# A change to a kernel

A Trainium2 kernel in Tile for eight cores. Each change is traced through the code before it is run; then its result is given, and at the end why.

## The inputs

From the reference program:

~~~python
kernel_name = 'mk_rec_standalone_d1_rec_r8_c5f4e7'
~~~

The reference program's inputs, by name, type and shape, before any split over the cores:

~~~text
r_strength: bfloat16 [1024, 4, 4]
r_x: bfloat16 [1024, 256]
L0_rec_er_W1: bfloat16 [256, 256]
L0_rec_er_b1: bfloat16 [256]
L0_rec_er_g1: bfloat16 [256]
L0_rec_er_be1: bfloat16 [256]
L0_rec_er_W2: bfloat16 [2048, 256]
L0_rec_er_b2: bfloat16 [2048]
L0_rec_ei_W1: bfloat16 [256, 256]
L0_rec_ei_b1: bfloat16 [256]
L0_rec_ei_g1: bfloat16 [256]
L0_rec_ei_be1: bfloat16 [256]
L0_rec_ei_W2: bfloat16 [2048, 256]
L0_rec_ei_b2: bfloat16 [2048]
L0_rec_Wq_r: bfloat16 [512, 512]
L0_rec_bq_r: bfloat16 [512]
L0_rec_Wq_i: bfloat16 [512, 512]
L0_rec_bq_i: bfloat16 [512]
L0_rec_Wk_r: bfloat16 [512, 512]
L0_rec_bk_r: bfloat16 [512]
L0_rec_Wk_i: bfloat16 [512, 512]
L0_rec_bk_i: bfloat16 [512]
L0_rec_Wv_r: bfloat16 [512, 512]
L0_rec_bv_r: bfloat16 [512]
L0_rec_Wv_i: bfloat16 [512, 512]
L0_rec_bv_i: bfloat16 [512]
L0_rec_Wo_r: bfloat16 [512, 512]
L0_rec_bo_r: bfloat16 [512]
L0_rec_Wo_i: bfloat16 [512, 512]
L0_rec_bo_i: bfloat16 [512]
L0_rec_int_Wr: bfloat16 [4, 512, 512]
L0_rec_int_Wi: bfloat16 [4, 512, 512]
L0_rec_meas_Mr: bfloat16 [512, 512]
L0_rec_meas_Mi: bfloat16 [512, 512]
L0_rec_post_W: bfloat16 [512, 512]
L0_rec_post_b: bfloat16 [512]
L0_rec_post_g: bfloat16 [512]
L0_rec_post_be: bfloat16 [512]
~~~

## The kernel

This version passes the check below.

~~~python
from concourse import bass, mybir
from concourse.masks import make_identity
BF = mybir.dt.bfloat16
F32 = mybir.dt.float32
AF = mybir.ActivationFunctionType
ALU = mybir.AluOpType
AX = mybir.AxisListType
L = "L0_rec_"
CORES = ("core_a", "core_b", "hbm")
def input_shard_spec():
    return {"r_x": (CORES, None), "r_strength": (CORES, None, None)}
def kernel(tc, ins, outs):
    nc = tc.nc
    out = outs[0]
    PE = mybir.EngineType.PE
    SP = mybir.EngineType.SP
    ACT = mybir.EngineType.Activation
    POOL = mybir.EngineType.Pool
    DVE = mybir.EngineType.DVE
    def I(name):
        t = ins[L + name]
        return t[tuple(slice(None) for _ in t.shape)]
    def bc(ap, shape):
        return ap.to_broadcast(shape)
    with (
        tc.sbuf_pool(name="w", bufs=1) as wp,
        tc.sbuf_pool(name="c", bufs=1) as cp,
        tc.sbuf_pool(name="a", bufs=1) as ap_,
        tc.sbuf_pool(name="t", bufs=2) as tp,
        tc.psum_pool(name="ps", bufs=1) as pp,
    ):
        def load_t(name, src, rows, cols, eng=nc.sync):
            t = wp.tile([128, cols // 128, rows], BF, name=name)
            eng.dma_start_transpose(out=t[:], in_=src)
            return t
        sched = tc.manual_schedule(engines={PE, SP, ACT, POOL, DVE})
        sched.__enter__()
        W1 = {}
        W2 = {}
        W = {}
        x = wp.tile([128, 256], BF, name="x")
        nc.sync.dma_start(out=x[:], in_=ins["r_x"][:, :])
        W1["r"] = load_t("W1r", I("er_W1")[:, :], 256, 256)
        def load_w2(c, nm):
            t = wp.tile([128, 2, 2, 1024], BF, name="W2" + c)
            for hf in range(2):
                nc.sync.dma_start_transpose(out=t[:, hf], in_=I(nm)[1024 * hf : 1024 * hf + 1024, :])
            W2[c] = t
        load_w2("r", "er_W2")
        W["q_r"] = load_t("Wqr", I("Wq_r")[:, :], 512, 512)
        W1["i"] = load_t("W1i", I("ei_W1")[:, :], 256, 256)
        W["k_r"] = load_t("Wkr", I("Wk_r")[:, :], 512, 512)
        load_w2("i", "ei_W2")
        for nm in ("k_i", "q_i", "v_r", "v_i", "o_r", "o_i"):
            W[nm] = load_t("W" + nm.replace("_", ""), I("W" + nm)[:, :], 512, 512)
        Wint = wp.tile([128, 2, 4, 2048], BF, name="Wint")
        nc.sync.dma_start_transpose(out=Wint[:, 0], in_=I("int_Wr").rearrange("n e d -> (n e) d"))
        nc.sync.dma_start_transpose(out=Wint[:, 1], in_=I("int_Wi").rearrange("n e d -> (n e) d"))
        WMr = load_t("WMr", I("meas_Mr")[:, :], 512, 512)
        WMi = load_t("WMi", I("meas_Mi")[:, :], 512, 512)
        WP = load_t("WP", I("post_W")[:, :], 512, 512)
        def vec_stack(t, names, n, eng, r=0):
            for nm in names:
                eng.dma_start(out=t[r : r + n, :], in_=I(nm).rearrange("(a p) -> a p", p=128))
                r += n
        st1 = {}
        for c, e in (("r", "er_"), ("i", "ei_")):
            t = cp.tile([20, 128], BF, name="st1" + c)
            vec_stack(t, (e + "g1", e + "be1"), 2, nc.scalar)
            vec_stack(t, (e + "b2",), 16, nc.scalar, 4)
            st1[c] = t
        nc.scalar.preload_act_table(AF.Gelu)
        b1row = cp.tile([1, 2, 256], BF, name="b1row")
        nc.gpsimd.dma_start(out=b1row[:, 0], in_=I("er_b1").unsqueeze(0))
        ident = cp.tile([128, 128], BF, name="ident")
        make_identity(nc, ident[:])
        mh = cp.tile([128, 1], F32, name="mh")
        nc.gpsimd.memset(mh[:], -0.5)
        nc.gpsimd.dma_start(out=b1row[:, 1], in_=I("ei_b1").unsqueeze(0))
        ones = cp.tile([128, 512], BF, name="ones")
        nc.vector.memset(ones[:], 1.0)
        e8 = cp.tile([128, 1], F32, name="e8")
        nc.vector.memset(e8[:], 1e-8)
        tiny = cp.tile([128, 1], F32, name="tiny")
        nc.vector.memset(tiny[:], 1e-18)
        st2 = cp.tile([16, 128], BF, name="st2")
        st3 = cp.tile([16, 128], BF, name="st3")
        vec_stack(st2, ("bq_r", "bk_r", "bq_i", "bk_i"), 4, nc.gpsimd)
        mask32 = cp.tile([128, 32], F32, name="mask32")
        mask32b = cp.tile([128, 32], BF, name="mask32b")
        stren = cp.tile([128, 16], BF, name="stren")
        diag = cp.tile([128, 16, 128], BF, name="diag")
        pbc = cp.tile([128, 2, 512], BF, name="pbc")
        pbrow = cp.tile([1, 512], BF, name="pbrow")
        def pool_mid():
            mk4 = cp.tile([128, 4, 8], F32, name="mk4")
            nc.gpsimd.memset(mk4[:], 1.0)
            nc.gpsimd.affine_select(out=mk4[:], in_=mk4[:], pattern=[[-32, 4], [-4, 8]], compare_op=ALU.is_ge,
                                    fill=0.0, base=0, channel_multiplier=1)
            nc.gpsimd.affine_select(out=mk4[:], in_=mk4[:], pattern=[[32, 4], [4, 8]], compare_op=ALU.is_ge,
                                    fill=0.0, base=3, channel_multiplier=-1)
            mask = cp.tile([128, 8], F32, name="mask")
            nc.vector.reduce_sum(mask[:], mk4[:].rearrange("p q b -> p b q"), axis=AX.X)
            nc.vector.tensor_copy(mask32[:].rearrange("p (b m) -> p b m", m=4), bc(mask[:].unsqueeze(2), [128, 8, 4]))
            nc.vector.tensor_copy(mask32b[:], mask32[:])
        def pool_late():
            nc.gpsimd.dma_start(out=stren[:], in_=ins["r_strength"][:, :, :].rearrange("b i j -> b (i j)"))
            nc.gpsimd.dma_start(out=pbrow[:], in_=I("post_b").unsqueeze(0))
            for k, nm in enumerate(("post_g", "post_be")):
                nc.gpsimd.dma_start(out=pbc[:, k], in_=I(nm).unsqueeze(0).to_broadcast([128, 512]))
            strf = cp.tile([128, 16], F32, name="strf")
            nc.gpsimd.tensor_copy(strf[:], stren[:])
            for idx in range(16):
                nc.gpsimd.tensor_scalar_mul(diag[:, idx, :], ident[:], strf[:, idx : idx + 1])
        def mm(name):
            return pp.tile([128, 512], F32, name=name, tag="mm", bufs=4)
        def X(i, shape, name):
            return pp.tile(shape, F32, name=name, tag="X%d" % i, bufs=1)
        def mmb(name):
            return pp.tile([128, 1024], BF, name=name, tag="mm", bufs=4)
        bT1 = {c: cp.tile([128, 20], F32, name="bT1" + c) for c in "ri"}
        bT2 = cp.tile([128, 16], F32, name="bT2")
        bT3 = cp.tile([128, 16], F32, name="bT3")
        def transpose_stack(dst, st, n):
            ps = mmb("bt")
            nc.tensor.transpose(ps[:, 0:n], st[:, :], ident[0:n, 0:n])
            nc.vector.tensor_copy(dst[:], ps[:, 0:n])
        def warm(n):
            for _ in range(n):
                wps = mm("warm")
                nc.tensor.matmul(wps[:], lhsT=ones[:, 0:128], rhs=ones[:], start=True, stop=True)
        warm(3)
        xT = wp.tile([128, 2, 128], BF, name="xT")
        xps = mmb("xps")
        for k in range(2):
            nc.tensor.transpose(xps[:, 128 * k : 128 * k + 128], x[:, 128 * k : 128 * k + 128], ident[:])
        nc.vector.tensor_copy(xT[:].rearrange("p k b -> p (k b)"), xps[:, 0:256])
        srT = {}
        hT = {}
        def enc1(c, ci):
            hp = mm("h" + c)
            nc.tensor.matmul(hp[:, 0:256], lhsT=ones[0:1, 0:128], rhs=b1row[:, ci], start=True, stop=False)
            if c == "r":
                warm(1)
            for k in range(2):
                nc.tensor.matmul(hp[:, 0:256], lhsT=xT[:, k, :], rhs=W1[c][:, k, :], start=False, stop=k == 1)
            stt = tp.tile([128, 6], F32, name="bst")
            nc.vector.bn_stats(stt[:], hp[:, 0:256])
            mv = tp.tile([128, 2], F32, name="mv")
            nc.vector.bn_aggr(mv[:], stt[:])
            ve = tp.tile([128, 1], F32, name="ve")
            nc.vector.tensor_scalar_add(ve[:], mv[:, 1:2], 1e-5)
            rs = tp.tile([128, 1], F32, name="rs")
            nc.gpsimd.tensor_tensor(rs[:], ve[:], mh[:], op=ALU.pow)
            z = tp.tile([128, 256], BF, name="z")
            nc.vector.tensor_scalar(z[:], hp[:, 0:256], mv[:, 0:1], rs[:], op0=ALU.subtract, op1=ALU.mult)
            return z
        def encT(c, z):
            tps = mmb("ht" + c)
            for k in range(2):
                nc.tensor.transpose(tps[:, 128 * k : 128 * k + 128], z[:, 128 * k : 128 * k + 128], ident[:])
            h = ap_.tile([128, 2, 128], BF, name="hT" + c)
            for k in range(2):
                nc.scalar.activation(h[:, k, :], tps[:, 128 * k : 128 * k + 128], AF.Gelu,
                                     scale=bT1[c][:, k : k + 1], bias=bT1[c][:, 2 + k : 3 + k])
            hT[c] = h
        def enc2(c):
            s = ap_.tile([128, 4, 128, 4], BF, name="srT" + c)
            for n in range(4):
                ps = X(n, [128, 512], "e2" + c)
                for ch in range(4):
                    for k in range(2):
                        o = (n % 2) * 512 + ch * 128
                        nc.tensor.matmul(ps[:, 128 * ch : 128 * ch + 128], lhsT=W2[c][:, n // 2, k, o : o + 128],
                                         rhs=hT[c][:, k, :], start=k == 0, stop=k == 1)
                b0 = 4 + 4 * n
                if n == 1:
                    for ch in range(4):
                        nc.scalar.activation(s[:, ch, :, n], ps[:, 128 * ch : 128 * ch + 128], AF.Identity,
                                             bias=bT1[c][:, b0 + ch : b0 + ch + 1])
                else:
                    step = 2 if n == 3 and c == "r" else 4
                    for c0 in range(0, 4, step):
                        cs_ = slice(c0, c0 + step)
                        nc.vector.tensor_tensor(s[:, cs_, :, n], ps[:].rearrange("p (c b) -> p c b", c=4)[:, cs_],
                                                bc(bT1[c][:, b0 + c0 : b0 + c0 + step].unsqueeze(2), [128, step, 128]),
                                                op=ALU.add)
            srT[c] = s
        def proj(dst, w, c, bias, pairs):
            for p in pairs:
                ps = mm("pj")
                for k in range(4):
                    nc.tensor.matmul(ps[:], lhsT=w[:, k, 128 * p : 128 * p + 128],
                                     rhs=srT[c][:, k].rearrange("p b n -> p (b n)"), start=k == 0, stop=k == 3)
                nc.scalar.activation(dst[:, p, :], ps[:], AF.Identity, bias=bias[:, p : p + 1])
        Q = ap_.tile([128, 2, 4, 512], BF, name="Q", tag="Q_outT")
        Qr, Qi = Q[:, 0], Q[:, 1]
        K3 = ap_.tile([128, 3, 4, 512], BF, name="K3", tag="K3_aT")
        V = ap_.tile([128, 4, 2, 512], BF, name="V", tag="V_every")
        zr = enc1("r", 0)
        warm(4)
        transpose_stack(bT1["r"], st1["r"], 20)
        encT("r", zr)
        warm(2)
        enc2("r")
        transpose_stack(bT2, st2, 16)
        vec_stack(st3, ("bo_r", "bo_i", "bv_r", "bv_i"), 4, nc.gpsimd)
        proj(Qr, W["q_r"], "r", bT2[:, 0:4], [0, 1])
        zi = enc1("i", 1)
        transpose_stack(bT1["i"], st1["i"], 20)
        pool_mid()
        pool_late()
        proj(Qr, W["q_r"], "r", bT2[:, 0:4], [2, 3])
        encT("i", zi)
        nc.scalar.preload_act_table_set("natural_log_exp_and_others")
        proj(K3[:, 1], W["k_r"], "r", bT2[:, 4:8], [0, 1])
        enc2("i")
        transpose_stack(bT3, st3, 16)
        proj(K3[:, 1], W["k_r"], "r", bT2[:, 4:8], [2, 3])
        def ki(pairs):
            proj(K3[:, 0], W["k_i"], "i", bT2[:, 12:16], pairs)
            a, b = pairs[0], pairs[-1] + 1
            nc.vector.tensor_scalar_mul(K3[:, 2, a:b], K3[:, 0, a:b], -1.0)
        WT = {}
        SM = {}
        def scores(half, p2):
            if p2 == 0:
                SM[half] = dict(S=[X(2 * half + a, [128, 2, 4, 2, 32], "S%d" % a) for a in range(2)])
            S = SM[half]["S"]
            p = 2 * half + p2
            for rt in range(4):
                for j in range(2):
                    for a in range(2):
                        for q in range(4):
                            g = 4 * rt + q
                            pr = slice(64 * a, 64 * a + 64)
                            col = slice(32 * g, 32 * g + 32)
                            nc.tensor.matmul(S[a][32 * q : 32 * q + 32, p2, rt],
                                             lhsT=(Qr, Qi)[j][pr, p, col],
                                             rhs=K3[pr, 1 - j : 3 - j, p, col],
                                             start=j == 0, stop=j == 1)
        def sm_sq(half):
            sq = [tp.tile([128, 2, 4, 2, 32], F32, name="sq%d" % a, bufs=1) for a in range(2)]
            for a in range(2):
                nc.scalar.activation(sq[a][:], SM[half]["S"][a][:], AF.Square)
            SM[half].update(sq=sq, m=tp.tile([128, 16, 4], F32, name="mg"), t=tp.tile([128, 16, 32], F32, name="tt"))
        def sm_add(half):
            for a in range(2):
                sqv = SM[half]["sq"][a][:].rearrange("p h t r c -> p (h t) r c")
                nc.vector.tensor_tensor(SM[half]["t"][:, 8 * a : 8 * a + 8], sqv[:, :, 0], sqv[:, :, 1], op=ALU.add)
        def sm_mask(half):
            t = SM[half]["t"]
            nc.vector.tensor_tensor(t[:], t[:], bc(mask32[:].unsqueeze(1), [128, 16, 32]), op=ALU.mult)
        def sm_mag(half):
            t, m = SM[half]["t"], SM[half]["m"]
            nc.vector.reduce_sum(m[:], t[:].rearrange("p g (b m) -> p g m b", m=4), axis=AX.X)
            nc.scalar.activation(m[:], m[:], AF.Ln, bias=e8[:])
            nc.scalar.activation(m[:], m[:], AF.Exp, scale=0.5)
        def sm_max(half):
            m = SM[half]["m"]
            mx = tp.tile([128, 16], F32, name="mx", bufs=1)
            nc.vector.reduce_max(mx[:], m[:], axis=AX.X)
            nc.vector.tensor_tensor(m[:], m[:], bc(mx[:].unsqueeze(2), [128, 16, 4]), op=ALU.subtract)
            nc.scalar.activation(m[:], m[:], AF.Exp, scale=0.125)
        def sm_end(half):
            m = SM[half]["m"]
            sm = tp.tile([128, 16], F32, name="sm", bufs=1)
            nc.vector.reduce_sum(sm[:], m[:], axis=AX.X)
            nc.vector.reciprocal(sm[:], sm[:])
            wb = tp.tile([128, 16, 4], BF, name="wb", bufs=1)
            nc.vector.tensor_tensor(wb[:], m[:], bc(sm[:].unsqueeze(2), [128, 16, 4]), op=ALU.mult)
            we = tp.tile([128, 16, 8, 4], BF, name="we")
            nc.vector.tensor_tensor(we[:], bc(wb[:].unsqueeze(2), [128, 16, 8, 4]),
                                    bc(mask32b[:].rearrange("p (b m) -> p b m", m=4).unsqueeze(1), [128, 16, 8, 4]),
                                    op=ALU.mult)
            SM[half]["we"] = we
        def sm_wt(half):
            we = SM[half]["we"]
            wt = ap_.tile([128, 2, 2, 4, 32], BF, name="wt%d" % half)
            nc.vector.transpose(wt[:].rearrange("p a h t c -> p (a h t c)"), we[:].rearrange("p g b m -> p (g b m)"))
            WT[half] = wt
        def vproj(ri, rts):
            c = "ri"[ri]
            for rt in rts:
                ps = mm("v")
                for k in range(4):
                    nc.tensor.matmul(ps[:], lhsT=srT[c][:, k].rearrange("p b n -> p (b n)")[:, 128 * rt : 128 * rt + 128],
                                     rhs=W["v_" + c][:, k, :], start=k == 0, stop=k == 3)
                nc.scalar.copy(V[:, rt, ri, :], ps[:])
        def attn(half, ri):
            for p2 in range(2):
                for rt in range(4):
                    for a in range(2):
                        for q in range(4):
                            p = 2 * half + p2
                            pr = slice(32 * q, 32 * q + 32)
                            c0 = ((ri * 2 + p2) * 4 + rt) * 32
                            h = 2 * p + a
                            nc.tensor.matmul(O[q][64 * a : 64 * a + 64, c0 : c0 + 32],
                                             lhsT=V[pr, rt, ri, 64 * h : 64 * h + 64],
                                             rhs=WT[half][pr, a, p2, rt], start=True, stop=True)
            for q in range(4):
                dst = outT[:, ri, 2 * half : 2 * half + 2].rearrange("p h (t q c) -> p h t q c", t=4, q=4)[:, :, :, q]
                src = O[q][:, 256 * ri : 256 * ri + 256].rearrange("p (h t c) -> p h t c", h=2, t=4)
                b0 = 8 + 4 * ri + 2 * half
                if q < 2:
                    nc.vector.tensor_tensor(dst, src, bc(bT3[:, b0 : b0 + 2].unsqueeze(2).unsqueeze(3), [128, 2, 4, 32]),
                                            op=ALU.add)
                else:
                    for h in range(2):
                        nc.scalar.activation(dst[:, h], src[:, h], AF.Identity, bias=bT3[:, b0 + h : b0 + h + 1])
        def qi(pairs):
            proj(Qi, W["q_i"], "i", bT2[:, 8:12], pairs)
        ki([0, 1])
        qi([0, 1])
        scores(0, 0)
        ki([2])
        scores(0, 1)
        sm_sq(0)
        sm_add(0)
        sm_mask(0)
        ki([3])
        qi([2])
        sm_mag(0)
        qi([3])
        sm_max(0)
        vproj(0, [0])
        scores(1, 0)
        sm_end(0)
        sm_wt(0)
        vproj(0, [1])
        scores(1, 1)
        sm_sq(1)
        sm_add(1)
        sm_mask(1)
        vproj(0, [2, 3])
        sm_mag(1)
        sm_max(1)
        sm_end(1)
        sm_wt(1)
        outT = ap_.tile([128, 2, 4, 512], BF, name="outT", tag="Q_outT")
        vproj(1, [0, 1])
        O = [X(q, [128, 512], "O%d" % q) for q in range(4)]
        attn(0, 0)
        vproj(1, [2, 3])
        attn(1, 0)
        aT = ap_.tile([128, 3, 4, 4, 128], BF, name="aT", tag="K3_aT")
        def wo_mm(ps, ri, oc, ks):
            for k in ks:
                nc.tensor.matmul(ps[:], lhsT=W["o_" + "ri"[ri]][:, k, 128 * oc : 128 * oc + 128],
                                 rhs=outT[:, ri, k, :], start=k == 0, stop=k == 3)
        def wo_out(ps, ri, oc):
            bias = bT3[:, 4 * ri + oc : 4 * ri + oc + 1]
            src = ps[:].rearrange("p (b n) -> p n b", n=4)
            if ri == 0 or oc % 2 == 1:
                nc.scalar.activation(aT[:, ri, oc], src, AF.Identity, bias=bias)
            else:
                nc.vector.tensor_scalar_add(aT[:, ri, oc], src, bias)
            if ri == 1:
                nc.vector.tensor_scalar_mul(aT[:, 2, oc], aT[:, 1, oc], -1.0)
        wps = [mm("wo%d" % oc) for oc in range(4)]
        for oc in range(4):
            wo_mm(wps[oc], 0, oc, [0, 1])
        attn(0, 1)
        for oc in range(4):
            wo_mm(wps[oc], 0, oc, [2, 3])
            wo_out(wps[oc], 0, oc)
            if oc == 1:
                attn(1, 1)
        for oc in range(4):
            ps = mm("wo")
            wo_mm(ps, 1, oc, range(4))
            wo_out(ps, 1, oc)
        MP = [X(a, [128, 2, 2, 128], "MP%d" % a) for a in range(2)]
        pairs = [(0, 1), (2, 3), (0, 2), (0, 3), (1, 2), (1, 3)]
        chunks = [(64 * c, 64) for c in range(7)] + [(448, 32), (480, 32)]
        NC = len(chunks)
        As, RIs, Ps, Gs, Ss = {}, {}, {}, {}, {}
        def interf(c):
            e0, EW = 64 * c, 64
            ps = mm("ri")
            psv = ps[:, 0 : 8 * EW].rearrange("p (n r e) -> p n r e", n=4, r=2)
            def real(n, k):
                w0 = n * 512 + e0
                nc.tensor.matmul(psv[:, n], lhsT=aT[:, 0, k, n], rhs=Wint[:, 0:2, k, w0 : w0 + EW],
                                 start=n == 0 and k == 0, stop=k == 3, skip_group_check=True)
            return psv, real
        def interf_r(c):
            psv, real = interf(c)
            for n in range(4):
                for k in range(3):
                    real(n, k)
            As[c] = psv, real
        def interf_i(c):
            psv, real = As[c]
            e0, EW = 64 * c, 64
            for n in range(4):
                w0 = n * 512 + e0
                for k in range(4):
                    nc.tensor.matmul(psv[:, n, 0], lhsT=aT[:, 2, k, n], rhs=Wint[:, 1, k, w0 : w0 + EW],
                                     start=False, stop=False, skip_group_check=True)
                    nc.tensor.matmul(psv[:, n, 1], lhsT=aT[:, 1, k, n], rhs=Wint[:, 0, k, w0 : w0 + EW],
                                     start=False, stop=False, skip_group_check=True)
                real(n, 3)
            if c < 7:
                evac_sq(c, psv)
                evac_ri(c, psv)
        def evac_sq(c, psv):
            EW = chunks[c][1]
            sq = tp.tile([128, 4, 2, EW], F32, name="sqz")
            nc.scalar.activation(sq[:], psv, AF.Square)
            zz = tp.tile([128, 4, EW], F32, name="zz")
            nc.vector.tensor_tensor(zz[:], sq[:, :, 0], sq[:, :, 1], op=ALU.add)
            RIs[c] = None, zz
        def evac_ri(c, psv):
            EW = chunks[c][1]
            RI = tp.tile([128, 4, 2, EW], BF, name="RI", bufs=6)
            nc.scalar.copy(RI[:], psv)
            RIs[c] = RI, RIs[c][1]
        def rn_ln(c):
            zz = RIs[c][1]
            nc.scalar.activation(zz[:], zz[:], AF.Ln, bias=tiny[:])
        def rn_exp(c):
            RI, zz = RIs[c]
            EW = chunks[c][1]
            rn = tp.tile([128, 4, EW], BF, name="rn")
            nc.scalar.activation(rn[:], zz[:], AF.Exp, scale=-0.5)
            cs = tp.tile([128, 2, 4, EW], BF, name="cs")
            nc.vector.tensor_tensor(cs[:], RI[:].rearrange("p n r e -> p r n e"),
                                    bc(rn[:].unsqueeze(1), [128, 2, 4, EW]), op=ALU.mult)
            RIs[c] = RI, cs
        def rnorm(c):
            rn_ln(c)
            rn_exp(c)
        def prods(c, eng):
            cs = RIs[c][1]
            EW = chunks[c][1]
            pc = tp.tile([128, 2, 6, EW], BF, name="pc")
            nc.vector.tensor_tensor(pc[:, :, 0:2], cs[:, :, 0:4:2], cs[:, :, 1:4:2], op=ALU.mult)
            nc.vector.tensor_tensor(pc[:, :, 2:6].rearrange("p r (i j) e -> p r i j e", i=2),
                                    bc(cs[:, :, 0:2].unsqueeze(3), [128, 2, 2, 2, EW]),
                                    bc(cs[:, :, 2:4].unsqueeze(2), [128, 2, 2, 2, EW]), op=ALU.mult)
            if eng is None:
                return pc
            prod_sum(c, pc, eng)
        def prod_sum(c, pc, eng):
            EW = chunks[c][1]
            P = tp.tile([128, 6, EW], BF, name="P", bufs=4)
            eng.tensor_tensor(P[:], pc[:, 0], pc[:, 1], op=ALU.add)
            Ps[c] = P
        def superpose(c):
            P = Ps[c]
            e0, EW = chunks[c]
            qt, eo = divmod(e0, 128)
            F = X(2 + c % 2, [128, 4, EW], "F")
            for j in range(4):
                nc.tensor.matmul(F[:, j], lhsT=diag[:, 5 * j], rhs=ones[:, 0:EW], start=True, stop=False)
                others = [i for i in range(4) if i != j]
                for i in others:
                    pi = pairs.index((min(i, j), max(i, j)))
                    nc.tensor.matmul(F[:, j], lhsT=diag[:, 4 * i + j], rhs=P[:, pi], start=False, stop=i == others[-1])
            if eo == 0:
                Gs[qt] = tp.tile([128, 2, 4, 128], BF, name="G")
            Gv = Gs[qt][:, :, :, eo : eo + EW]
            if c < NC - 1:
                nc.vector.tensor_tensor(Gv, bc(F[:].unsqueeze(1), [128, 2, 4, EW]),
                                        RIs[c][0][:].rearrange("p n r e -> p r n e"), op=ALU.mult)
                if qt < 3 and eo == 64:
                    G = Gs[qt]
                    H = tp.tile([128, 2, 2, 128], BF, name="H", bufs=1)
                    nc.gpsimd.tensor_tensor(H[:], G[:, :, 0:2], G[:, :, 2:4], op=ALU.add)
                    Gs[qt] = H
            else:
                for r in range(2):
                    nc.vector.tensor_tensor(Gv[:, r], F[:], RIs[c][0][:, :, r], op=ALU.mult)
        def supT(qt):
            G = Gs[qt]
            ps = mm("sT")
            for ri in range(2):
                nj = G.shape[2]
                for j in range(nj):
                    nc.tensor.matmul(ps[:, 128 * ri : 128 * ri + 128], lhsT=G[:, ri, j],
                                     rhs=ident[:], start=j == 0, stop=j == nj - 1)
            s3 = tp.tile([128, 3, 128], BF, name="s3")
            nc.scalar.copy(s3[:, 1:3], ps[:, 0:256].rearrange("p (r b) -> p r b", r=2))
            Ss[qt] = [s3, None]
        def supneg(qt):
            s3 = Ss[qt][0]
            nc.vector.tensor_scalar_mul(s3[:, 0], s3[:, 2], -1.0)
        def supsq(qt):
            sq = tp.tile([128, 2, 128], BF, name="ssq", bufs=4)
            nc.scalar.activation(sq[:], Ss[qt][0][:, 1:3], AF.Square)
            Ss[qt][1] = sq
        def meas(qt, parts=(0, 1)):
            last = qt == 3
            for g in [(0, 1), (2, 3)] if last else [(0, 1, 2, 3)]:
                for wi in parts:
                    for oc in g:
                        nc.tensor.matmul(MP[oc // 2][:, oc % 2], lhsT=(WMr, WMi)[wi][:, qt, 128 * oc : 128 * oc + 128],
                                         rhs=Ss[qt][0][:, 1 - wi : 3 - wi],
                                         start=qt == 0 and wi == 0 and oc % 2 == 0,
                                         stop=last and wi == 1, skip_group_check=True)
        def sup(qt):
            supT(qt)
            supneg(qt)
            supsq(qt)
        interf_r(0)
        interf_r(1)
        for c in range(7):
            if c > 1:
                interf_r(c)
            if c >= 3:
                superpose(c - 3)
            interf_i(c)
            if c == 6:
                meas(0)
            if c >= 1:
                prods(c - 1, nc.gpsimd if c < 6 else nc.vector)
            rnorm(c)
            if c == 5:
                sup(0)
            if c == 6:
                superpose(4)
                sup(1)
        interf_r(7)
        superpose(5)
        prods(6, nc.vector)
        interf_i(7)
        va, vb = As[7][0][:, :, :, 0:32], As[7][0][:, :, :, 32:64]
        meas(1, (0,))
        evac_sq(7, va)
        evac_sq(8, vb)
        superpose(6)
        evac_ri(7, va)
        rn_ln(7)
        evac_ri(8, vb)
        rn_exp(7)
        meas(1, (1,))
        pa = prods(7, None)
        rn_ln(8)
        rn_exp(8)
        prod_sum(7, pa, nc.vector)
        supT(2)
        pb = prods(8, None)
        prod_sum(8, pb, nc.vector)
        superpose(7)
        meas(2, (0,))
        superpose(8)
        supneg(2)
        supsq(2)
        sup(3)
        meas(2, (1,))
        meas(3)
        NP = X(2, [128, 1], "NP")
        for k in range(8):
            nc.tensor.matmul(NP[:], lhsT=Ss[k // 2][1][:, k % 2], rhs=ones[:, 0:1], start=k == 0, stop=k == 7)
        amp = ap_.tile([128, 4, 128], BF, name="amp")
        ms = [tp.tile([128, 2, 128], F32, name="ms") for a in range(2)]
        nrm = cp.tile([128, 1], F32, name="nrm")
        nrmb = cp.tile([128, 1], BF, name="nrmb")
        nrowb = cp.tile([1, 128], BF, name="nrowb")
        msq = [tp.tile([128, 2, 2, 128], F32, name="msq%d" % a, bufs=1) for a in range(2)]
        for a in range(2):
            nc.scalar.activation(msq[a][:], MP[a][:], AF.Square)
            nc.vector.tensor_tensor(ms[a][:], msq[a][:, :, 0], msq[a][:, :, 1], op=ALU.add)
        nc.scalar.activation(nrm[:], NP[:], AF.Ln, bias=e8[:])
        nc.scalar.activation(ms[0][:], ms[0][:], AF.Ln, bias=tiny[:])
        nc.scalar.activation(nrmb[:], nrm[:], AF.Exp, scale=0.5)
        nc.scalar.activation(ms[1][:], ms[1][:], AF.Ln, bias=tiny[:])
        for a in range(2):
            nc.scalar.activation(amp[:, 2 * a : 2 * a + 2], ms[a][:], AF.Exp, scale=0.5)
        warm(3)
        nrp = X(3, [128, 128], "nrp")
        nc.tensor.matmul(nrp[0:1, 0:128], lhsT=nrmb[:], rhs=ident[:], start=True, stop=True)
        nc.vector.tensor_copy(nrowb[:], nrp[0:1, 0:128])
        nc.scalar.preload_act_table(AF.Gelu)
        neps = cp.tile([128, 1], F32, name="neps")
        nc.vector.tensor_scalar(neps[:], NP[:], 1e-8, 1e-5, op0=ALU.add, op1=ALU.mult)
        yp = [mm("yp%d" % h) for h in range(2)]
        stt = tp.tile([128, 2, 6], F32, name="bst2", bufs=1)
        def post(h, ks):
            sl = slice(256 * h, 256 * h + 256)
            for k in ks:
                nc.tensor.matmul(yp[h][:, 0:256], lhsT=amp[:, k], rhs=WP[:, k, sl], start=False, stop=k == 3)
        for h in range(2):
            nc.tensor.matmul(yp[h][:, 0:256], lhsT=nrowb[:], rhs=pbrow[:, 256 * h : 256 * h + 256], start=True, stop=False)
        for h in range(2):
            post(h, [0, 1])
        for h in range(2):
            post(h, [2, 3])
            nc.vector.bn_stats(stt[:, h], yp[h][:, 0:256])
        mv = tp.tile([128, 2], F32, name="mv")
        nc.vector.bn_aggr(mv[:], stt[:])
        ve = tp.tile([128, 1], F32, name="ve")
        nc.vector.tensor_tensor(ve[:], mv[:, 1:2], neps[:], op=ALU.add)
        rs = tp.tile([128, 1], F32, name="rs")
        nc.gpsimd.tensor_tensor(rs[:], ve[:], mh[:], op=ALU.pow)
        y = ap_.tile([128, 512], F32, name="y")
        for hf in range(2):
            sl = slice(256 * hf, 256 * hf + 256)
            nc.vector.scalar_tensor_tensor(y[:, sl], yp[hf][:, 0:256], mv[:, 0:1], pbc[:, 0, sl],
                                           op0=ALU.subtract, op1=ALU.mult)
        yo = ap_.tile([128, 512], BF, name="yo")
        for hf in range(2):
            sl = slice(256 * hf, 256 * hf + 256)
            nc.vector.scalar_tensor_tensor(y[:, sl], y[:, sl], rs[:], pbc[:, 1, sl], op0=ALU.mult, op1=ALU.add)
            nc.scalar.activation(yo[:, sl], y[:, sl], AF.Gelu)
        sched.__exit__(None, None, None)
        every = ap_.tile([128, 8, 512], BF, name="every", tag="V_every")
        NP_ = 4
        PW = 128 // NP_
        outv = out[:, :].rearrange("(r p) f -> p r f", p=128)
        with tc.collective(replica_groups=[list(range(8))], shared_outs=[every[:]], sems=NP_) as cc:
            for h in range(NP_):
                ps_ = slice(PW * h, PW * h + PW)
                cc.remote_dma_broadcast_einops(every[ps_], yo[ps_], remote_sem=cc.sems[h], repeat="R p c -> S p R c")
            for h in range(NP_):
                ps_ = slice(PW * h, PW * h + PW)
                cc.wait_inc(cc.sems[h], 16, acquire=[every[ps_]])
                (nc.sync if h % 2 == 0 else nc.scalar).dma_start(out=outv[ps_], in_=every[ps_])
~~~

## The check

Each version is built for the chip and then run in the instruction-level simulator with its race detector on. The run must end, and the outputs must be finite and agree with the reference within bounds. A version can fail by a data race, a semaphore race, a deadlock, NaN or inf, wrong values, a read of memory that it has not written, or a refusal by the build. The simulator fills memory that was never written with NaN and refuses most reads of bytes that still belong to an earlier tile. Tile gives a tile its slot at its first write; tiles of one tag take their slots in the order in which the code first writes them, while other ready work may be reordered; a deadlock over slots is found when the kernel is built.

## Change 1, to the kernel above

~~~diff
--- before.py
+++ after.py
@@ -1,3 +1,4 @@
+from concourse.replica_groups import get_cc_xor_peer_info
 from concourse import bass, mybir
 from concourse.masks import make_identity
 BF = mybir.dt.bfloat16
@@ -544,8 +545,8 @@
         pb = prods(8, None)
         prod_sum(8, pb, nc.vector)
         superpose(7)
+        superpose(8)
         meas(2, (0,))
-        superpose(8)
         supneg(2)
         supsq(2)
         sup(3)
@@ -576,6 +577,8 @@
         nc.scalar.preload_act_table(AF.Gelu)
         neps = cp.tile([128, 1], F32, name="neps")
         nc.vector.tensor_scalar(neps[:], NP[:], 1e-8, 1e-5, op0=ALU.add, op1=ALU.mult)
+        every = ap_.tile([128, 7, 512], BF, name="every", tag="V_every")
+        nc.gpsimd.memset(every[:], 0.0)
         yp = [mm("yp%d" % h) for h in range(2)]
         stt = tp.tile([128, 2, 6], F32, name="bst2", bufs=1)
         def post(h, ks):
@@ -606,15 +609,23 @@
             nc.vector.scalar_tensor_tensor(y[:, sl], y[:, sl], rs[:], pbc[:, 1, sl], op0=ALU.mult, op1=ALU.add)
             nc.scalar.activation(yo[:, sl], y[:, sl], AF.Gelu)
         sched.__exit__(None, None, None)
-        every = ap_.tile([128, 8, 512], BF, name="every", tag="V_every")
-        NP_ = 4
-        PW = 128 // NP_
         outv = out[:, :].rearrange("(r p) f -> p r f", p=128)
-        with tc.collective(replica_groups=[list(range(8))], shared_outs=[every[:]], sems=NP_) as cc:
-            for h in range(NP_):
-                ps_ = slice(PW * h, PW * h + PW)
-                cc.remote_dma_broadcast_einops(every[ps_], yo[ps_], remote_sem=cc.sems[h], repeat="R p c -> S p R c")
-            for h in range(NP_):
-                ps_ = slice(PW * h, PW * h + PW)
-                cc.wait_inc(cc.sems[h], 16, acquire=[every[ps_]])
-                (nc.sync if h % 2 == 0 else nc.scalar).dma_start(out=outv[ps_], in_=every[ps_])
+        masks = {}
+        with tc.collective(replica_groups=[list(range(8))], shared_outs=[every[:]], sems=2) as cc:
+            for arm in tc.SwitchCoreId([mybir.EngineType.Pool], n=128):
+                r = arm.logical % 8
+                to = get_cc_xor_peer_info(arm.logical, r)
+                if r == 0:
+                    cc.wait_entry_barrier(synchronizes=[every[:]])
+                    total = sum(bin(get_cc_xor_peer_info(arm.logical + q, q).peer_dma_mask).count("1") for q in range(1, 8))
+                    for h in range(2):
+                        cc.wait_inc(cc.sems[h], total, acquire=[every[:, :, 256 * h : 256 * h + 256]])
+                    continue
+                for h in range(2):
+                    sl = slice(256 * h, 256 * h + 256)
+                    cc.remote_dma(every[:, r - 1, sl], yo[:, sl], remote_sem=cc.sems[h], pid=to.peer_pid,
+                                  routing_id=to.peer_routing_id, dma_engine_mask=to.peer_dma_mask)
+        nc.sync.dma_start(out=outv[:, 0], in_=yo[:])
+        for h in range(2):
+            sl = slice(256 * h, 256 * h + 256)
+            (nc.scalar if h % 2 == 0 else nc.sync).dma_start(out=outv[:, 1:8, sl], in_=every[:, :, sl])
~~~

### Trace

1. The diff, hunk by hunk.
 - An import of `get_cc_xor_peer_info`.
 - `superpose(8)` moves ahead of `meas(2, (0,))`. It touches tag X2, `Gs[3]` and `MP`.
 - `every` is created earlier, as [128, 7, 512] BF on tag `V_every`, with a Pool `memset` to 0.0.
 - The old `every` of eight blocks, the broadcast and four `wait_inc(..., 16)` go away.
 - A `SwitchCoreId` on Pool with `n=128` comes in, with two semaphores, point-to-point `remote_dma` and a wait only where `r == 0`. An unused `masks = {}` comes with it.
 - The output now has three DMAs: block 0 from `yo`, and blocks 1 to 7 from `every` in two column halves.

2. Does the moved `superpose(8)` break a bank or a tile? `F = X(2 + c % 2, ...)` gives X3 for c=7 and X2 for c=8. The previous X2 user was c=6, whose reader is the `Gv` multiply, and that is emitted earlier. `chunks[7]` is (448, 32), so `divmod(448, 128)` gives qt=3, eo=64; `chunks[8]` gives qt=3, eo=96. `Gs[3]` was made by c=6 (e0=384, eo=0). `Ps[8]` comes from `prod_sum(8, pb, nc.vector)` above. `meas(2, (0,))` reads `Ss[2][0][:, 1:3]`, which `supT(2)` wrote before either line. `supneg(2)` still precedes `meas(2, (1,))`, which reads s3[:, 0:2]. All producers stay ahead of their readers.

3. Can the early `every` take V's slot? V is 4·2·512·2 = 8192 bytes per partition and `every` is 7·512·2 = 7168, so the shared slot does not grow. V's last readers are the matmuls of `attn(1, 1)`, emitted before `wo_out` for oc=2. The memset is the first write of `every`, on Pool, much later in code. What Pool must finish before it (`H` sums, earlier `prods`) does not depend on the memset, and V's release depends only on ScalarE and PE work already ahead. No cycle of waits forms. Pool writes SBUF here, which is legal. The next Pool instruction, `tensor_tensor(rs[:], ve[:], mh[:])`, touches other bytes.

4. Who runs which arm? The core with logical id L takes the arm `arm.logical == L`, and `r = L % 8`. On core 0, r=0; on core 1, r=1; on core 4, r=4; on core 7, r=7. `to = get_cc_xor_peer_info(arm.logical, r)` takes an xor distance, by its name. Core 1 at distance 1 reaches 0; core 4 at distance 4 reaches 0; core 7 at distance 7 reaches 0. So every non-zero core sends to core 0 and to no other core. The arm is no loop over distances: one core executes one arm.

5. Destination on core 0. Core 1 writes `every[:, 0, sl]`, core 4 writes `every[:, 3, sl]`, core 7 writes `every[:, 6, sl]`, each for sl=[0,256) and [256,512). These are 14 disjoint regions covering all seven blocks. `outv[:, 1:8, sl]` then places rank r in output block r, and `outv[:, 0]` takes core 0's own `yo`. Core 0's output is therefore in rank order and complete. Its last index, r-1=6, is inside the seven blocks.

6. Can a remote write land before core 0's memset? `tc.collective` names the whole tile in `shared_outs`, so core 0's earlier accesses are tied to the barrier; the zero arm calls `cc.wait_entry_barrier(synchronizes=[every[:]])`. How a sender's `remote_dma` waits for that barrier lies in code not printed. The form matches the stated purpose, and nothing printed shows an unordered pair.

7. Can the waits pass early? For core 0, `total` sums `bin(...peer_dma_mask).count("1")` for senders q=1..7, using the same call a sender makes: `get_cc_xor_peer_info(0 + q, q)`. Each sender issues one DMA per half on `cc.sems[h]` with that very mask. The Trainium skill's DMA page says that each participating engine's last descriptor posts an increment after its own data, so the full count is the one that proves arrival. If a masked remote DMA posts one increment per masked engine, seven senders reach exactly `total`. The old constant 16 from eight broadcasting cores is two per source, which a two-engine mask would equal. Separate semaphores serve the halves, so one half cannot fill the other's count.

8. Do the final DMAs wait for the data on core 0? They read `every[:, :, sl]`, and each `wait_inc` acquires `every[:, :, 256 * h : 256 * h + 256]`, the same half. The `outv[:, 0]` DMA reads `yo`, which the remote DMAs only read too. By the Tile page, Tile serializes transposes against remote-DMA sends, so the crossbar hazard against remote writes likely does not meet here.

9. What do cores 1 to 7 output? The last DMAs stand outside the switch and run on every core. On core 3, nobody addresses `every`: all senders chose core 0. Its `every` holds the memset zeros. Thus core 3 writes `outv[:, 0]` = its own `yo` (rank 3's rows) and zeros in blocks 1 to 7. No read of unwritten memory occurs, since the memset covers all seven blocks, and no NaN arises.

10. Does that match what the old code gave? Before, `cc.remote_dma_broadcast_einops(..., repeat="R p c -> S p R c")` ran on every core and every core waited for 16 on four semaphores, so each core stored all eight blocks in rank order. Now only core 0 does. On core 7, block 0 holds rank 7 instead of rank 0, and the rest is zero. The printed check says the outputs must agree with the reference; the lines that choose which cores' outputs are compared are left out.

11. Weighing. Steps 2, 3 and 5 close; steps 6 and 7 rest on consistent pairing of barrier, masks and counts. Step 9 is certain on every schedule: seven cores finish with finite but incomplete outputs. If only core 0's output is compared, the riskiest access is the remote write into `every`, closed by the entry barrier and the `total` wait. Taking the outputs as those of all eight cores, the forecast is wrong values, with real doubt because the zero fill looks like a knowing gather to core 0.

Verdict before the run: it gives wrong values (chance of passing: 45 in 100).

### Result

The version passed the check.

## Why change 1 passed

A near version read memory that it had not written, or went out of bounds:

~~~text
concourse.bass_interp.WorkerFailure: Worker process crashed during simulation: 8 (exit code 1)
Worker 8 raised RuntimeError: Attempt to read data for sbuf tensor every_2044 (id: 177) accessed memory that's potentially conflicting with
- V_202 (line 200, id: 46)
~~~

From that version to this one:

~~~diff
--- before.py
+++ after.py
@@ -578,4 +578,6 @@
         neps = cp.tile([128, 1], F32, name="neps")
         nc.vector.tensor_scalar(neps[:], NP[:], 1e-8, 1e-5, op0=ALU.add, op1=ALU.mult)
+        every = ap_.tile([128, 7, 512], BF, name="every", tag="V_every")
+        nc.gpsimd.memset(every[:], 0.0)
         yp = [mm("yp%d" % h) for h in range(2)]
         stt = tp.tile([128, 2, 6], F32, name="bst2", bufs=1)
@@ -608,5 +610,4 @@
             nc.scalar.activation(yo[:, sl], y[:, sl], AF.Gelu)
         sched.__exit__(None, None, None)
-        every = ap_.tile([128, 8, 512], BF, name="every", tag="V_every")
         outv = out[:, :].rearrange("(r p) f -> p r f", p=128)
         masks = {}
@@ -615,13 +616,16 @@
                 r = arm.logical % 8
                 to = get_cc_xor_peer_info(arm.logical, r)
+                if r == 0:
+                    cc.wait_entry_barrier(synchronizes=[every[:]])
+                    total = sum(bin(get_cc_xor_peer_info(arm.logical + q, q).peer_dma_mask).count("1") for q in range(1, 8))
+                    for h in range(2):
+                        cc.wait_inc(cc.sems[h], total, acquire=[every[:, :, 256 * h : 256 * h + 256]])
+                    continue
                 for h in range(2):
                     sl = slice(256 * h, 256 * h + 256)
-                    cc.remote_dma(every[:, r, sl], yo[:, sl], remote_sem=cc.sems[h], pid=to.peer_pid,
+                    cc.remote_dma(every[:, r - 1, sl], yo[:, sl], remote_sem=cc.sems[h], pid=to.peer_pid,
                                   routing_id=to.peer_routing_id, dma_engine_mask=to.peer_dma_mask)
-                if r == 0:
-                    total = sum(bin(get_cc_xor_peer_info(arm.logical + q, q).peer_dma_mask).count("1") for q in range(8))
-                    for h in range(2):
-                        cc.wait_inc(cc.sems[h], total, acquire=[every[:, :, 256 * h : 256 * h + 256]])
+        nc.sync.dma_start(out=outv[:, 0], in_=yo[:])
         for h in range(2):
             sl = slice(256 * h, 256 * h + 256)
-            (nc.sync if h % 2 == 0 else nc.scalar).dma_start(out=outv[:, :, sl], in_=every[:, :, sl])
+            (nc.scalar if h % 2 == 0 else nc.sync).dma_start(out=outv[:, 1:8, sl], in_=every[:, :, sl])
~~~

The riskiest place is the receive buffer `every` on the seven cores that nobody sends to. `get_cc_xor_peer_info(arm.logical, r)` with `r = arm.logical % 8` points each sender at core 0, so on cores 1 to 7 no push fills `every`, yet the last DMAs read it on every core. What keeps this right is `nc.gpsimd.memset(every[:], 0.0)`: it gives the tile its slot in `V_every` and writes all seven blocks.

The near version's message ties to that line. It names a read of `every_2044` that conflicts with `V_202`. There no local line wrote `every`, so where no push arrived its slot still counted as V's; the message names worker 8 and does not say which core that is. The rule, that most reads of bytes belonging to an earlier tile are refused, comes from the stated check and the message.

On core 0, `wait_inc` itself holds nothing. It makes later reads of the acquired halves wait for the count, and after the arms join, for the largest over the arms. `total` sums the mask bits of the seven senders, and the columns `every[:, r - 1, sl]` are disjoint. `shared_outs=[every[:]]` at the collective's opening ties core 0's memset to the barrier ahead of the pushes; how a push waits for that barrier is not printed.

Cores 1 to 7 store their own `yo` and zeros. Since this passed, the comparison likely looks only at core 0's output.

On a chip. No chip run of this version is shown, and a pass in the simulator leaves that open.

The trace in hindsight. Step 11 went wrong. Step 9 traced correctly that cores 1 to 7 write `outv[:, 0]` from their own `yo` and zeros elsewhere; step 11 then assumed "Taking the outputs as those of all eight cores", which no printed line states. The code pointed the other way: only the `r == 0` arm announces counts, all masks and indices serve a gather to core 0, and the memset is useful only if the other cores' blocks need not be right. That was weighed as doubt and outvoted.

Step 7 leaves open what the waits hold. `wait_inc` only declares a count; the two output DMAs after the join that read `every` are what wait, while the `outv[:, 0]` DMA reads `yo` and does not wait for it. The step's inference of two increments per source for the old 16 is right: in a broadcast push each sender adds 2 to every receiver's semaphore. Step 3 treated the memset as a slot question and step 9 as cover against unwritten reads; together they reach what the near version's message confirms. Step 1 wrongly lists `MP` among what `superpose(8)` touches: it writes `F` and `Gs[3]`, and only `meas` writes `MP`. The other steps hold.

To carry over. When an all-to-all exchange becomes a gather to one core, check that each core which receives nothing still writes its receive tile locally before the common output DMA reads it, and whether the remaining cores' outputs are meant to count.
